# A change to a kernel

A Trainium2 kernel in raw Bass. Each change is traced through the code before it is run; then its result is given, and at the end why.

## The inputs

From the reference program:

~~~python
kernel_name = 'mk_gnn_resnorm_d2_gnn_r32_375d34'
~~~

The reference program's inputs, by name, type and shape:

~~~text
x: float32 [3125, 256]
src: int32 [53125]
dst: int32 [53125]
edge_weight: float32 [53125]
L0_gnn_W_self: float32 [3, 256, 256]
L0_gnn_W_neigh: float32 [3, 256, 256]
L0_gnn_bias: float32 [3, 256]
~~~

## The kernel

This version passes the check below. Parts that the changes do not touch are left out, as marked.

~~~python
from contextlib import ExitStack
import concourse.bass as bass
from concourse import mybir
ALU = mybir.AluOpType
ACT = mybir.ActivationFunctionType
# ... lines 6 to 11 stand in the diff
E = 53125
LAYERS = 3
NP = 125
NT = N // NP
G5 = 5
NG = N // G5
GT = NG // NT
WIN = 128
ROWS = E // NP
KT = D // 128
LO = 2048.0
CHUNKS = (7, 6, 6, 6)
CW = max(CHUNKS)
STARTS = [sum(CHUNKS[:c]) for c in range(len(CHUNKS))]
BANKS = (4, 3, 3, 3, 3, 3, 3, 3)
BANK_STARTS = [sum(BANKS[:u]) for u in range(len(BANKS))]
# ... lines 28 to 36 stand in the diff
EPS = 1e-5
MAGIC = 12582912.0
HI_MAX = 60000.0
SLOTS = 3
def before(v, period, slots):
    if v >= slots:
        return v - slots
    last = (period - 1) - ((period - 1 - v) % slots)
    return last - period
def after(engine, sem, count):
    if isinstance(count, int) and count <= 0:
        return
    engine.wait_ge(sem, count)
# ... lines 50 to 65 left out
def build(nc, x, pairs, dst, heads, ew, w_self, w_neigh, bias, bias_cols, out, feat_t, g_feat, g_matrix):
    with ExitStack() as ctx:
# ... lines 68 to 77 left out
        hot_mem = sb("hot", [128, 4 * NP * CW], F16)
        hot = hot_mem[:, :].rearrange("p (r s n) -> p r s n", r=2, s=2)
# ... lines 80 to 84 left out
        ident = sb("ident", [128, 128], F32)
# ... lines 86 to 89 left out
        rest_t = sb("rest", [128, 2 * D], F32)
        h_sb = sb("h", [NP, 2, D], F32)
        rest = rest_t[0:NP, :].rearrange("p (r f) -> p r f", r=2)
# ... lines 93 to 96 left out
        small = sb("small", [NP, 64], F32)
        general = sb("general", [1, 1], I32)
        ramp = early[:, 0:NP * CW].rearrange("p (v n) -> p v n", n=CW)
        key_src = early[:, NP * CW:NP * CW + NG]
        key_dst = early[:, NP * CW + NG:NP * CW + 2 * NG]
# ... lines 102 to 104 left out
        w1 = late[:, 0:KT * D].rearrange("p (k n) -> p k n", k=KT)
        bias_row = late[0:NP, KT * D:KT * D + D]
        ramp_d = late[:, 768:768 + D]
# ... lines 108 to 123 left out
        x_turned = area(11072, G5, KT * NP, counts_mem_wide[:, :].bitcast(F32))
        rest_all = area(12352, NT, D)
        lo_scale = tmp[:, 18752:18752 + D]
        work = hot_mem[:, :].bitcast(F32)
# ... lines 128 to 139 stand in the diff
        mix = ps("mix", [128, 512])
        built = [turn[1], mix]
        msg = [own[1], agg[0], own[0], agg[1]]
        rows_in, heads_in = sem("rows_in"), sem("heads_in")
        found_in, win_in, win_w_in = sem("found_in"), sem("win_in"), sem("win_w_in")
        bias_in, bias_row_in, wn_in, ws_in = sem("bias_in"), sem("bias_row_in"), sem("wn_in"), sem("ws_in")
        feat_loaded = [sem(f"feat_loaded{q}") for q in range(G5)]
        x_turned_stored = [sem(f"x_turned_stored{q}") for q in range(G5)]
# ... lines 148 to 154 left out
        hot_ok, summed, kept = sem("hot_ok"), sem("summed"), sem("kept")
        xt_kept, feat_read = sem("xt_kept"), sem("feat_read")
# ... lines 157 to 159 left out
        h_turned, ht_kept = sem("h_turned"), sem("ht_kept")
        late_ok, edges_ok, edges_turned, factor_ok, scattered, w1_ok = (
            sem("late_ok"), sem("edges_ok"), sem("edges_turned"), sem("factor_ok"), sem("scattered"), sem("w1_ok"))
        xb_ok, var_ok, root_ok, mixed, out_ok = (
            sem("xb_ok"), sem("var_ok"), sem("root_ok"), sem("mixed"), sem("out_ok"))
# ... lines 165 to 167 left out
        var2_ok, root2_ok, res_ok = sem("var2_ok"), sem("root2_ok"), sem("res_ok")
        x_tiles = x.rearrange("(r p b) f -> r p b f", r=G5, p=NP)
        out_tiles = out.rearrange("(r p b) f -> r p b f", r=G5, p=NP)
        self_w = w_self.rearrange("l (k p) n -> l p k n", p=128)
# ... lines 172 to 177 stand in the diff
            return feat_out[:, q, 0:KT * NP].rearrange("p (k n) -> p k n", k=KT)
        per_row = [len([b for b in range(G5) if b % SLOTS == q]) for q in range(SLOTS)]
        def nth(n, j, b):
            if b < 0:
# ... lines 182 to 218 left out
        @block.sync
        def _(sp):
            sp.dma_start(heads_i, heads.rearrange("(a r) -> a r", a=1).broadcast_to([NP, ROWS])
                         ).then_inc(heads_in, 16)
# ... lines 223 to 234 stand in the diff
                        for q in range(G5 if j == 0 else 0):
                            sp.wait_ge(x_turned_stored[q], 16 * G5)
                    elif n % 2 == 0:
                        for q in range(SLOTS):
                            sp.wait_ge(feat_stored[q], 16 * per_row[q] * (G5 * (layer - 1) + j + 1))
                    for b in range(G5):
                        q, slot = b % SLOTS, feat_in[:, b % SLOTS, :]
                        if n % 2 == 0:
                            q, slot = b, wide_slot(b)
                            if j > 0:
                                sp.wait_ge(feat_read, NT * n + G5 * (j - 1) + b + 1)
                            elif b < SLOTS:
                                sp.wait_ge(feat_read, NT * n + before(b, G5, SLOTS) + 1)
                            else:
                                out_q = (2, 0)[b - SLOTS]
                                sp.wait_ge(feat_stored[out_q], 16 * per_row[out_q] * G5 * layer)
                        elif j == 0 and b < SLOTS:
                            sp.wait_ge(feat_read, NT * n - G5 + b + 1)
                        else:
                            sp.wait_ge(feat_read, NT * n + G5 * j + before(b, G5, SLOTS) + 1)
                        sp.dma_start(slot[:, 0:KT * NP], feat_t[layer, G5 * j + b]).then_inc(feat_loaded[q], 16)
                        if n == 5:
                            if j == 0 and b < SLOTS:
                                sp.wait_ge(feat_read, NT * n)
                                sp.wait_ge(feat_stored[b], 16 * per_row[b] * G5 * (LAYERS - 1))
# ... lines 260 to 264 left out
            for layer in range(LAYERS):
                if layer:
                    load_features(layer, 2 * layer)
                    sp.wait_ge(feat_read, 2 * NT * layer)
                    sp.dma_start(ws[:, :, :], self_w[layer]).then_inc(ws_in, 16)
                load_features(layer, 2 * layer + 1)
                if layer + 1 < LAYERS:
                    sp.wait_ge(feat_read if layer else msg_ok, NT * (2 * layer + 1))
                    sp.dma_start(wn[:, :, :], neigh_w[layer + 1]).then_inc(wn_in, 16)
        @block.gpsimd
        def _(pool):
            nc.gpsimd.memset(ident[:, :], 0.0).then_inc(pool_step, 1)
# ... lines 277 to 300 left out
            def see_tile(layer, j, b):
                at = 2 * (NT * layer + G5 * j + b)
                pool.wait_ge(hi_ok, NT * layer + G5 * j + b + 1)
                pool.wait_ge(range_seen, at + 2)
                tile = messages[:, G5 * j + b, 0:D]
                nc.gpsimd.tensor_tensor(square[:, :], tile, tile, ALU.mult).then_inc(range_seen, 1)
                pool.wait_ge(range_seen, at + 3)
                nc.gpsimd.tensor_tensor(squares[:, :], squares[:, :], square[:, :], ALU.add).then_inc(range_seen, 1)
# ... lines 309 to 313 left out
            nc.gpsimd.memset(lo_scale, LO).then_inc(pool_step, 1)
            pool.wait_ge(pool_step, 2)
            def low(j):
                for b in range(G5):
                    pool.wait_ge(rest_ok, G5 * j + b + 1)
                    nc.gpsimd.tensor_tensor(messages[:, G5 * j + b, D:2 * D], rest_all[:, G5 * j + b, :], lo_scale,
                                            ALU.mult).then_inc(lo_ok, 1)
            rows(pool, low)
            see_range(0)
            pool.wait_ge(hot_ok, NC_ROW * G5)
# ... lines 324 to 327 left out
            pool.dma_start(bias_row, bias[LAYERS - 1:LAYERS, :].broadcast_to([NP, D])).then_inc(bias_row_in, 16)
            see_range(1)
            pool.wait_ge(bias_row_in, 16)
            def store_out(j, b):
                j, b = (j - 1, b + G5) if b < 0 else (j, b)
                pool.wait_ge(res_ok, G5 * j + b + 1)
                pool.dma_start(out_tiles[j, :, b, :], res_sb[:, b % 2, :]).then_inc(out_stored[b % 2], 16)
            def add_bias(j):
                for b in range(G5):
                    q = b % SLOTS
# ... lines 338 to 347 stand in the diff
            nc.gpsimd.memset(square[:, :], 0.0).then_inc(special_done, 1)
            def general_path():
                nc.gpsimd.iota(g_ramp, pattern=[[1, N]], base=0, channel_multiplier=0,
# ... lines 351 to 356 left out
                with pool.Fori(0, ROWS) as r:
# ... lines 358 to 377 left out
        def _(pe):
            pe.wait_ge(constants, 3)
            pe.wait_ge(wn_in, 16)
            def first_messages(j):
                def message(j, b):
                    j, b = (j - 1, b + G5) if b < 0 else (j, b)
                    pe.wait_ge(xt_kept, G5 * j + b + 1)
                    after(pe, rest_ok, G5 * j + before(b, G5, 4) + 1)
                    for k in range(KT):
                        ins = nc.tensor.matmul(msg[b % 4][0:NP, 0:D], halves(x_turned[:, b, :])[:, k, :],
                                               wn[:, k, :], start=(k == 0), stop=(k == KT - 1))
                    ins.then_inc(msg_ok, 1)
                for b in range(G5):
                    pe.wait_ge(feat_loaded[b], 16 * loaded(0, j, b))
                    after(pe, xt_kept, G5 * j + before(b, G5, 2) + 1)
                    for k in range(KT):
                        ins = nc.tensor.transpose(turn[b % 2][:, k * NP:(k + 1) * NP],
                                                  wide_slot(b)[0:NP, k * 128:(k + 1) * 128],
                                                  ident[0:NP, 0:NP])
                    ins.then_inc(feat_read, 1)
# ... lines 398 to 406 left out
            pe.wait_ge(xt_kept, NT)
            for bank, keys in ((own, vc), (turn, vd)):
                for t in range(5):
                    to = bank[t // 4][:, WIN * (t % 4):WIN * (t % 4) + NP]
                    ins = nc.tensor.transpose(to, keys[:, t, :], ident[0:NP, 0:NP])
            ins.then_inc(keys_turned, 1)
            pe.wait_ge(keys_kept, 4)
            def count(j, b, g):
                k = max(k for k in range(NB_TILE) if BANK_STARTS[k] <= g)
                u, at = b * NB_TILE + k, (g - BANK_STARTS[k]) * NP
                if g in STARTS:
                    pe.wait_ge(hot_ok, NC_ROW * j + b * len(CHUNKS) + STARTS.index(g) + 1)
# ... lines 419 to 423 left out
                ins = nc.tensor.matmul(built[u % 2][0:NP, at:at + NP], one[0], one[1],
                                       start=True, stop=True)
                if at == (BANKS[k] - 1) * NP:
                    ins.then_inc(summed, 1)
            for b in range(G5):
                for g in range(GT):
                    count(0, b, g)
            def turn_h(layer, j, b):
                t = NT * layer + G5 * j + b
                pe.wait_ge(h_ok, t + 1)
# ... lines 434 to 440 stand in the diff
                def mix_h(j, b):
                    t = G5 * j + b
                    pe.wait_ge(ht_kept, 2 * NT + t + 1)
                    after(pe, out_ok, t)
                    for k in range(KT):
                        ins = nc.tensor.matmul(mix[0:NP, 0:D], ut_sb[:, b % G5 % 2, k, :], w1[:, k, :],
                                               start=(k == 0), stop=(k == KT - 1))
                    ins.then_inc(mixed, 1)
                def turn_edges():
                    pe.wait_ge(edges_ok, 1)
                    for q, window in enumerate((win_w, win_s, win_j)):
                        ins = nc.tensor.transpose(turn[1][:, q * GW:(q + 1) * GW], window[0:GW, :],
                                                  ident[0:GW, 0:GW])
# ... lines 454 to 462 stand in the diff
                        tile = NT * layer + G5 * j + b
                        lagged = not (isinstance(j, int) and j == 0 and b == 0)
                        read, base = (own_read, 0) if layer == 2 else (h_ok, NT * layer)
                        after(pe, read, base + G5 * j + before(b, G5, 3) + 1)
                        if build:
                            pe.wait_ge(kept, NB_ROW * (j + 1))
                        g = 0
                        for q in range(NT):
                            if not lagged and q in (0, 4):
                                pe.wait_ge(lo_ok, NT * (layer + 1) - (3 if q == 0 else 0))
                            ins = nc.tensor.matmul(agg[b % 3][0:NP, :], counts[:, G5 * q + b, bass.ds(j * NP, NP)],
                                                   messages[:, q, :], start=(q == 0), stop=(q == NT - 1))
                            if q == NT - 1:
                                ins.then_inc(agg_ok, 1)
                            if q == 6:
                                pe.wait_ge(feat_loaded[b % SLOTS], 16 * loaded(n, j, b))
                                after(pe, read, base + G5 * j + before(b, G5, 2) + 1)
                                for k in range(KT):
# ... lines 481 to 497 stand in the diff
                if layer == 0:
                    row(0, build=True)
                    with pe.Fori(1, G5 - 1) as j:
                        row(j, build=True)
                    pe.wait_ge(kept, NB_ROW * G5)
                    row(G5 - 1)
                elif layer == 1:
                    row(0)
                    with pe.Fori(1, 3) as j:
                        row(j)
                    row(3, edges=True, scattering=True)
                    row(4, scattering=True)
# ... lines 510 to 515 stand in the diff
                    turn_h(2, G5, -1)
                    mix_h(G5, -1)
            def messages_of(layer):
                n = 2 * layer
                pe.wait_ge(wn_in, 16 * (layer + 1))
                def row(j):
                    first = isinstance(j, int) and j == 0
                    for b in range(G5):
                        if first and b == 0:
                            pe.wait_ge(h_ok, NT * layer - 1)
                        if first and b == 2:
                            turn_h(layer - 1, G5, -1)
                        pe.wait_ge(feat_loaded[b], 16 * loaded(n, j, b))
                        after(pe, rest_ok, NT * layer + G5 * j + before(b, G5, 4) + 1)
                        for k in range(KT):
                            ins = nc.tensor.matmul(msg[b % 4][0:NP, 0:D], halves(wide_slot(b))[:, k, :],
                                                   wn[:, k, :], start=(k == 0), stop=(k == KT - 1))
                        ins.then_inc(feat_read, 1)
                rows(pe, row)
            aggregate(0)
# ... lines 536 to 542 stand in the diff
                with pe.Fori(0, ROWS) as r:
                    pe.wait_ge(g_key_ok, r + 1)
                    nc.tensor.transpose(turn[0][0:NP, 0:NP], g_keys, ident[0:NP, 0:NP]).then_inc(g_keys_t, 1)
                pe.wait_ge(g_in, 32)
                banks = agg + own + turn + [mix]
                for layer in range(LAYERS):
                    with pe.Fori(0, ROWS) as r:
# ... lines 550 to 557 left out
                    with pe.Fori(0, NT) as t:
                        at = t + (NT * layer + 1)
                        pe.wait_ge(g_tile_in, at * 32)
                        pe.wait_ge(g_mean_ok, at)
                        for q, side in enumerate((g_h, g_mean)):
                            for k in range(KT):
                                ins = nc.tensor.transpose(agg[0][:, (2 * q + k) * NP:(2 * q + k + 1) * NP],
                                                          side[:, k * 128:(k + 1) * 128], ident[0:NP, 0:NP])
                        ins.then_inc(g_turned, 1)
                        pe.wait_ge(g_kept, at if layer < 2 else t * 2 + (2 * NT + 1))
                        for q in range(4):
                            ins = nc.tensor.matmul(own[0][0:NP, 0:D], g_t[:, q, :], (ws, wn)[q // 2][:, q % 2, :],
                                                   start=(q == 0), stop=(q == 3))
                        ins.then_inc(g_prod, 1)
                        if layer == 2:
                            pe.wait_ge(g_unit, t + 1)
                            for k in range(KT):
                                ins = nc.tensor.transpose(agg[0][:, k * NP:(k + 1) * NP],
                                                          g_mean[:, k * 128:(k + 1) * 128], ident[0:NP, 0:NP])
                            ins.then_inc(g_turned, 1)
                            pe.wait_ge(g_kept, t * 2 + (2 * NT + 2))
                            for k in range(KT):
                                ins = nc.tensor.matmul(own[1][0:NP, 0:D], g_t[:, k, :], w1[:, k, :],
                                                       start=(k == 0), stop=(k == 1))
                            ins.then_inc(g_prod, 1)
            if_general(pe, general_path)
        @block.scalar
        def _(act):
            act.dma_start(rows_a, dst[0:E].rearrange("(p n) -> p n", n=ROWS)).then_inc(rows_in, 16)
            act.dma_start(rows_b, dst[1:E + 1].rearrange("(p n) -> p n", n=ROWS)).then_inc(rows_in, 16)
            def hi_of(layer, j, b):
                nc.scalar.activation(messages[:, G5 * j + b, 0:D], msg[b % 4][0:NP, 0:D], ACT.Copy).then_inc(hi_ok, 1)
            def first_row(j):
# ... lines 591 to 594 left out
                for b in range(G5):
                    tile = G5 * j + b
                    act.wait_ge(feat_read, tile + 1)
                    after(act, x_turned_stored[b], 16 * j)
                    after(act, msg_ok, tile - G5 + 1)
                    nc.scalar.activation(x_turned[:, b, :], turn[b % 2][:, 0:KT * NP],
# ... lines 601 to 608 stand in the diff
                first_row(j)
            hi(G5, -1)
            act.wait_ge(keys_turned, 1)
            for bank, keys in ((own, key_src), (turn, key_dst)):
                nc.scalar.activation(keys[:, 0:4 * NP].rearrange("p (t g) -> p t g", t=4),
                                     bank[0][:, :].rearrange("p (t g) -> p t g", g=WIN)[:, :, 0:NP],
                                     ACT.Copy).then_inc(keys_kept, 1)
                nc.scalar.activation(keys[:, 4 * NP:NG], bank[1][:, 0:NP], ACT.Copy).then_inc(keys_kept, 1)
# ... lines 617 to 619 left out
            for b in range(G5):
                act.wait_ge(x_turned_stored[b], 16 * G5)
            def keep_counts(j, b, units):
                for u in units:
                    m = BANKS[u]
                    act.wait_ge(summed, NB_ROW * j + b * NB_TILE + u + 1)
                    nc.scalar.activation(counts[:, :, bass.ds(j * NP + b * GT + BANK_STARTS[u], m)],
                                         built[u % 2][0:NP, 0:m * NP].rearrange(
                                             "p (m k) -> p k m", m=m), ACT.Copy).then_inc(kept, 1)
            for b in range(G5):
                keep_counts(0, b, range(NB_TILE))
            def keep_h(layer, j, b):
                j, b = (j - 1, b + G5) if b < 0 else (j, b)
                q, t = b % SLOTS, NT * layer + G5 * j + b
                act.wait_ge(h_turned, t + 1)
                after(act, feat_stored[q], 16 * (nth(layer, j, b) - 1))
                for k in range(KT):
                    ins = nc.scalar.activation(out_slot(q)[:, k, :], turn[0][:, k * NP:(k + 1) * NP], ACT.Relu,
                                               bias=bias_t[:, layer, k:k + 1])
                ins.then_inc(ht_kept, 1)
                act.wait_ge(ht_kept, t + 1)
# ... lines 641 to 655 left out
            def keep_hi(layer):
                act.wait_ge(agg_ok, NT * layer)
                act.wait_ge(range_seen, 2 * NT * layer + 2)
                def row(j):
                    for b in range(G5):
                        act.wait_ge(feat_read, 2 * NT * layer + G5 * j + b + 1)
# ... lines 662 to 666 left out
            def keep_row(j):
                for b in range(G5):
                    if not (isinstance(j, int) and j == 0 and b == 0):
                        keep_h(1, j, b - 1)
            keep_row(0)
            with act.Fori(1, 3) as j:
                keep_row(j)
            act.wait_ge(edges_turned, 1)
            nc.scalar.activation(turned, turn[1][:, 0:3 * GW].rearrange("p (q g) -> p q g", q=3),
# ... lines 676 to 705 stand in the diff
                act.wait_ge(g_zeroed, 1)
                for half in range(2):
                    act.dma_start(g_matrix.rearrange("(p n) a -> p (n a)", n=1024)[:, half * 512:half * 512 + 512],
                                  g_zero[0:64, :]).then_inc(g_cleared, 16)
                act.wait_ge(g_cleared, 32)
                with act.Fori(0, ROWS) as r:
                    act.dma_start(g_pair, pairs[bass.ds(r * NP, NP), :]).then_inc(g_pair_in, 16)
                    act.dma_start(g_w, ew[bass.ds(r * NP, NP)].rearrange("(p a) -> p a", a=1)).then_inc(g_w_in, 16)
                    act.wait_ge(g_scat, r * 16 + 16)
                act.dma_start(w1, g_matrix.rearrange("(k p n) a -> p k (n a)", k=KT, p=128)).then_inc(g_in, 16)
                for layer in range(LAYERS):
                    with act.Fori(0, ROWS) as r:
                        act.dma_start(g_pair, pairs[bass.ds(r * NP, NP), :]).then_inc(g_pair_in, 16)
# ... lines 719 to 722 left out
                    to = out if layer == LAYERS - 1 else g_feat[layer]
                    with act.Fori(0, NT) as t:
                        act.dma_start(g_h, feat[bass.ds(t * NP, NP), :]).then_inc(g_tile_in, 16)
                        act.dma_start(g_x, x[bass.ds(t * NP, NP), :]).then_inc(g_tile_in, 16)
                        for q in range(2 if layer == 2 else 1):
                            act.wait_ge(g_turned, t + (NT * layer + 1) if layer < 2 else t * 2 + (2 * NT + 1 + q))
                            n = 4 if q == 0 else 2
                            nc.scalar.activation(g_t[:, 0:n, :],
                                                 agg[0][:, 0:n * NP].rearrange("p (q n) -> p q n", q=n),
                                                 ACT.Copy).then_inc(g_kept, 1)
# ... lines 733 to 737 left out
                        act.dma_start(to[bass.ds(t * NP, NP), :], g_st).then_inc(g_stored, 16)
# ... lines 739 to 742 left out
        def _(dve):
# ... lines 744 to 758 left out
            def first_rest(j, b):
                tile = G5 * j + b
                dve.wait_ge(hi_ok, tile + 1)
                v.tensor_tensor(rest_all[:, tile, :], msg[b % 4][0:NP, 0:D], messages[:, tile, 0:D],
                                ALU.subtract).then_inc(rest_ok, 1)
# ... lines 764 to 775 left out
            def split(layer, tile, b):
                dve.wait_ge(hi_ok, NT * layer + tile + 1)
                after(dve, lo_ok, NT * layer + tile - b + before(b, G5, 2) + 1)
                v.tensor_tensor(rest[:, b % 2, :], msg[b % 4][0:NP, 0:D], messages[:, tile, 0:D],
                                ALU.subtract).then_inc(rest_ok, 1)
                dve.wait_ge(rest_ok, NT * layer + tile + 1)
                v.tensor_scalar(messages[:, tile, D:2 * D], rest[:, b % 2, :], LO, None, ALU.mult).then_inc(lo_ok, 1)
# ... lines 783 to 810 left out
            step(v.scalar_tensor_tensor(out=vd, in0=vd, scalar=5.0, in1=jd, op0=ALU.mult, op1=ALU.add))
            step(v.scalar_tensor_tensor(out=vd, in0=vb, scalar=25.0, in1=vd, op0=ALU.mult, op1=ALU.add))
            step(v.scalar_tensor_tensor(out=vd, in0=vd, scalar=1.0, in1=va, op0=ALU.add, op1=ALU.mult))
            v.tensor_scalar(vd, vd, 1.0, None, ALU.subtract).then_inc(keys_ok, 1)
            step(v.scalar_tensor_tensor(out=slot_j, in0=jd, scalar=1.0, in1=va, op0=ALU.add, op1=ALU.mult))
            step(v.tensor_copy(win_s[:, :], f_src[:, 0, :]))
            step(v.tensor_scalar(win_j[:, :], slot_j[:, 0, :], 1.0, None, ALU.subtract))
            dve.wait_ge(keys_kept, 4)
# ... lines 819 to 839 stand in the diff
                                        op0=ALU.is_gt, op1=ALU.mult))
            step.done()
# ... lines 842 to 861 stand in the diff
            step.end_rows(2 * G5)
            dve.wait_ge(summed, NB_ROW * G5)
            dve.wait_ge(late_ok, 2)
            step(v.memset(win_k, 0.0))
            step(v.tensor_scalar(win_v, win_j[0:GW, :], 0.0, None, ALU.is_ge))
            step(v.scalar_tensor_tensor(out=win_v, in0=win_s[0:GW, :], scalar=float(D), in1=win_v,
                                        op0=ALU.is_lt, op1=ALU.mult))
            step(v.scalar_tensor_tensor(out=win_q, in0=win_s[0:GW, :], scalar=5.0, in1=win_j[0:GW, :],
                                        op0=ALU.mult, op1=ALU.add))
            step(v.scalar_tensor_tensor(out=win_k[:, 0:WIN], in0=win_q, scalar=1.0, in1=win_v,
                                        op0=ALU.add, op1=ALU.mult))
            step.done()
            split_rows(1)
            def last_use(i):
                mine = win_k[:, bass.ds(i, NL)].unsqueeze(2).broadcast_to([GW, NL, WIN])
                theirs = win_k[:, 0:WIN].unsqueeze(1).broadcast_to([GW, NL, WIN])
                step(v.tensor_tensor(same, mine, theirs, ALU.is_equal))
                step(v.tensor_tensor(same, same, slot_no.unsqueeze(1).broadcast_to([GW, NL, WIN]), ALU.mult))
# ... lines 880 to 887 stand in the diff
                    last_use((G5 * j + b) * NL)
                    make_h(1, j, b).then_inc(h_ok, 1)
            row1(0)
            with dve.Fori(1, 3) as j:
                row1(j)
            step.base += 3 * 5 * G5
            step.start, step.k = step.base, 0
            step(v.tensor_tensor(last[:, 0:WIN], last[:, 0:WIN], slot_no, ALU.is_equal))
            step(v.scalar_tensor_tensor(out=last[:, 0:WIN], in0=win_k[:, 0:WIN], scalar=0.5, in1=last[:, 0:WIN],
# ... lines 897 to 913 stand in the diff
                step(v.bn_stats(small[:, at:at + 6], value))
                v.memset(small[:, 60:61], 0.0)
                v.bn_aggr(small[:, at + 6:at + 8], small[:, at:at + 6]).then_inc(var, 1)
                dve.wait_ge(root, t + 1)
                step(v.reciprocal(small[:, at + 9:at + 10], small[:, at + 8:at + 9]))
            def nth2(j, b):
                return (3, 2)[b % 2] * j + b // 2 + 1
            def finish(j, b):
                j, b = (j - 1, b + G5) if b < 0 else (j, b)
                t = G5 * j + b
# ... lines 924 to 930 stand in the diff
            def row2(j):
                step.row(j, 7 * G5)
# ... lines 933 to 948 stand in the diff
            step.base, step.k = step.base + 5 * 7 * G5 - 2, 0
            step.start = step.base
            dve.wait_ge(range_seen, 2 * NT * LAYERS + 2)
            step(v.tensor_reduce(small[:, 42:43], squares[:, :], AX.X, ALU.add))
            step(v.tensor_scalar(small[:, 42:43], small[:, 42:43], HI_MAX * HI_MAX, None, ALU.is_lt))
            step(v.scalar_tensor_tensor(out=small[:, 43:44], in0=small[:, 41:42], scalar=1.0,
                                        in1=small[:, 42:43], op0=ALU.add, op1=ALU.subtract))
            step(v.tensor_reduce(small[:, 44:45], degree[:, :], AX.X, ALU.add))
            v.memset(small[:, 45:46], 1.0).then_inc(checks_ok, 1)
            dve.wait_ge(checked, 1)
            step(v.tensor_scalar(small[0:1, 46:47], turn[1][0:1, 1:2], float(E), None, ALU.not_equal))
            step(v.tensor_scalar(small[0:1, 47:48], turn[1][0:1, 0:1], 0.0, None, ALU.is_gt))
            step(v.tensor_tensor(small[0:1, 46:47], small[0:1, 46:47], small[0:1, 47:48], ALU.max))
            v.tensor_copy(general[0:1, 0:1], small[0:1, 46:47]).then_inc(general_ok, 1)
            finish(G5, -1)
            def general_path():
                dve.wait_ge(g_const, 3)
                one = Steps(dve, g_step)
                one(v.tensor_copy(g_c[:, 0:1], g_part))
                one(v.tensor_scalar(g_later, g_ramp[:, 0:NP], g_c[:, 0:1], None, ALU.is_gt))
                one.done()
                per = 7
                with dve.Fori(0, ROWS) as r:
# ... lines 972 to 975 left out
                    one(v.tensor_tensor(g_c[:, 3:4], g_c[:, 3:4], g_c[:, 4:5], ALU.mult))
# ... lines 977 to 980 left out
                    v.tensor_scalar(g_keys, g_zero[:, 0:NP], g_c[:, 5:6], None, ALU.add).then_inc(g_key_ok, 1)
# ... lines 982 to 985 left out
                    v.scalar_tensor_tensor(out=g_c[:, 10:11], in0=g_c[:, 6:7], scalar=float(D * D), in1=g_c[:, 5:6],
                                           op0=ALU.mult, op1=ALU.add).then_inc(g_step2, 1)
                    dve.wait_ge(g_step2, r + 1)
                    v.tensor_scalar(g_idx, g_c[:, 10:11], float(D * D), None, ALU.add).then_inc(g_idx_ok, 1)
# ... lines 990 to 999 left out
                for layer in range(LAYERS):
                    one(v.memset(g_sum, 0.0))
                    one.done()
                    with dve.Fori(0, ROWS) as r:
# ... lines 1004 to 1007 left out
                        v.tensor_scalar(g_hot, g_ramp, g_c[:, 1:2], None, ALU.is_equal).then_inc(g_hot_ok, 1)
                        banks = agg + own + turn + [mix]
                        for t in range(NT):
                            dve.wait_ge(g_summed, r * NT + (layer * ROWS * NT + t + 1))
                            v.tensor_tensor(g_sum[:, t, :], g_sum[:, t, :], banks[t % len(banks)][0:NP, 0:D + 1],
                                            ALU.add).then_inc(g_added, 1)
# ... lines 1014 to 1017 left out
                    with dve.Fori(0, NT) as t:
                        one.row(t, per)
                        at = t + (NT * layer + 1)
                        degrees = g_sum[:, t, D:D + 1]
                        one(v.tensor_scalar(g_c[:, 2:3], degrees, 1.0, None, ALU.max))
                        one(v.reciprocal(g_c[:, 3:4], g_c[:, 2:3]))
                        v.tensor_scalar(g_mean, g_sum[:, t, 0:D], g_c[:, 3:4], None, ALU.mult).then_inc(g_mean_ok, 1)
                        dve.wait_ge(g_prod, at if layer < 2 else t * 2 + (2 * NT + 1))
# ... lines 1026 to 1028 left out
                        else:
                            dve.wait_ge(g_tile_in, at * 32)
# ... lines 1031 to 1044 left out
def kernel(x, src, dst, edge_weight, L0_gnn_W_self, L0_gnn_W_neigh, L0_gnn_bias):
# ... lines 1046 to 1066 left out
    feat_t = nc.dram_tensor("feat_t", (LAYERS, NT, 128, KT * NP), F32, kind="Internal").ap()
    g_feat = [nc.dram_tensor(f"g_feat{q}", (N, D), F32, kind="Internal").ap() for q in range(LAYERS - 1)]
    g_matrix = nc.dram_tensor("g_matrix", (D * D, 1), F32, kind="Internal").ap()
    build(nc, *args, out, feat_t, g_feat, g_matrix)
    return run(nc, [arrays], core_ids=[0]).results[0]["out"]
~~~

## The check

Each version is built for the chip and then run in the instruction-level simulator with its race detector on. The run must end, and the outputs must be finite and agree with the reference within bounds. A version can fail by a data race, a semaphore race, a deadlock, NaN or inf, wrong values, a read of memory that it has not written, or a refusal by the build. The simulator fills memory that was never written with NaN and refuses most reads of bytes that still belong to an earlier tile. The race detector takes semaphore waits and drains, with what follows from them, as order. Queue order serves between TensorE's matmuls and transposes, except in the row-tile case below; on another engine it does not order a compute instruction's write after an earlier compute instruction's read, whatever the distance. It also counts as data races, when nothing orders them, two engines on one PSUM bank and 32-partition quadrant, reads included; two matmuls from different row tiles of one tiling mode into one bank and quadrant; and two Pool instructions in which different Q7 cores both read or both write the same 16 partitions, the cores being counted from each operand's start partition. A wait on an engine's compute instruction covers its earlier compute instructions. Most reads of SBUF or PSUM bytes last written under another tensor's name are refused, padding included.

## Change 1, to the kernel above

~~~diff
--- before.py
+++ after.py
@@ -6,6 +6,7 @@
 AX = mybir.AxisListType
 F32 = mybir.dt.float32
 F16 = mybir.dt.float16
+BF16 = mybir.dt.bfloat16
 I32 = mybir.dt.int32
 N = 3125
 D = 256
@@ -28,9 +29,10 @@
 NB_TILE = len(BANKS)
 NB_ROW = G5 * NB_TILE
 NC_ROW = G5 * len(CHUNKS)
-HEAD = 8
-EARLY_BANKS = 2
+BUILD_SUMS = 22
+EARLY_BANKS = 4
 GW = 56
+GH = GW // 2
 GS = 7
 NL = 9
 LW = 15 * NL
@@ -128,12 +130,13 @@
         same = hot_mem[0:GW, 0:NL * WIN].rearrange("p (i n) -> p i n", n=WIN)
         win_k, last = hot_mem[0:GW, 1152:1152 + LW], hot_mem[0:GW, 1288:1288 + LW]
         win_v, win_q = work[0:GW, 712:712 + WIN], work[0:GW, 840:840 + WIN]
-        factor = work[:, 712:712 + 2 * D].rearrange("p (q f) -> p q f", q=2)
-        turned = work[:, 1224:1224 + 3 * GW].rearrange("p (q g) -> p q g", q=3)
-        hot_j = work[:, 1392:1392 + 5 * GW].rearrange("p (g j) -> p g j", j=5)
+        factor = work[:, 712:712 + D].bitcast(BF16).rearrange("p (q f) -> p q f", q=2)
+        turned = work[:, 968:968 + 3 * GW].rearrange("p (q g) -> p q g", q=3)
+        hot_j = work[:, 1136:1136 + 5 * GW // 2].bitcast(BF16).rearrange("p (g j) -> p g j", j=5)
+        parts = hot_mem[:, 2552:2552 + 15 * GW].bitcast(BF16).rearrange("p (q g j) -> p q g j", q=3, j=5)
+        part = work[:, 1696:1696 + GW // 2].bitcast(BF16)
         ut_sb = work[:, 0:2 * D].rearrange("p (q k n) -> p q k n", q=2, k=KT)[:, :, :, 0:NP]
         res_sb = work[0:NP, 512:512 + 2 * D].rearrange("p (q f) -> p q f", q=2)
-        agg_sb = rest
         agg = [ps(f"agg{q}", [128, 512]) for q in range(3)]
         own = [ps(f"own{q}", [128, 512]) for q in range(2)]
         turn = [ps(f"turn{q}", [128, 512]) for q in range(2)]
@@ -172,6 +175,8 @@
         neigh_w = w_neigh.rearrange("l (k p) n -> l p k n", p=128)
         def wide_slot(q):
             return feat_in[:, q, :] if q < SLOTS else feat_out[:, (2, 0)[q - SLOTS], :]
+        def h_of(layer, b):
+            return rest[:, 1, :] if layer == 2 and b % G5 == 4 else h_sb[:, b % G5 % 2, :]
         def halves(slot):
             return slot[:, 0:KT * NP].rearrange("p (k n) -> p k n", k=KT)
         def out_slot(q):
@@ -223,12 +228,19 @@
             sp.dma_start(bias_t[:, :, :], bias_cols).then_inc(bias_in, 16)
             sp.dma_start(wn[:, :, :], neigh_w[0]).then_inc(wn_in, 16)
             sp.dma_start(ws[:, :, :], self_w[0]).then_inc(ws_in, 16)
-            def load_x(j):
+            def load_x(j, b):
+                after(sp, feat_read, G5 * j + b - G5 + 1)
+                sp.dma_start(wide_slot(b)[0:NP, :], x_tiles[j, :, b, :]).then_inc(feat_loaded[b], 16)
+            def store_x(j):
                 for b in range(G5):
-                    after(sp, feat_read, G5 * j + b - G5 + 1)
-                    sp.dma_start(wide_slot(b)[0:NP, :], x_tiles[j, :, b, :]).then_inc(feat_loaded[b], 16)
+                    sp.wait_ge(xt_kept, G5 * j + b + 1)
+                    sp.dma_start(feat_t[0, G5 * j + b], x_turned[:, b, :]).then_inc(x_turned_stored[b], 16)
+                    if j + 1 < G5:
+                        load_x(j + 1, b)
+            for b in range(G5):
+                load_x(0, b)
             for j in range(G5):
-                load_x(j)
+                store_x(j)
             def load_features(layer, n):
                 def load(j):
                     if n == 1:
@@ -338,10 +350,11 @@
                     pool.wait_ge(x_loaded[q], 16 * nth(0, j, b))
                     nc.gpsimd.tensor_tensor(feat_out[0:NP, q, :], feat_out[0:NP, q, :], bias_row,
                                             ALU.add).then_inc(xb_ok, 1)
-                    if not (isinstance(j, int) and b == 0):
-                        store_out(j, b - 1)
+                    if not (isinstance(j, int) and b < 2):
+                        store_out(j, b - 2)
                     see_tile(2, j, b)
             rows(pool, add_bias)
+            store_out(G5, -2)
             store_out(G5, -1)
             pool.wait_ge(out_stored[0], 16 * 15)
             pool.wait_ge(out_stored[1], 16 * 10)
@@ -434,7 +447,7 @@
                 after(pe, ht_kept, t)
                 for k in range(KT):
                     ins = nc.tensor.transpose(turn[0][:, k * NP:(k + 1) * NP],
-                                              h_sb[:, b % G5 % 2, k * 128:(k + 1) * 128], ident[0:NP, 0:NP])
+                                              h_of(layer, b)[:, k * 128:(k + 1) * 128], ident[0:NP, 0:NP])
                 ins.then_inc(h_turned, 1)
             def aggregate(layer):
                 n = 2 * layer + 1
@@ -454,9 +467,12 @@
                     ins.then_inc(edges_turned, 1)
                 def scatter(g):
                     pe.wait_ge(factor_ok, g + 1)
+                    if g == GH:
+                        pe.wait_ge(w1_ok, 2)
                     for k, bank in enumerate((mix, turn[1])):
-                        ins = nc.tensor.matmul(bank[:, 5 * g:5 * g + 5], factor[:, g % 2, k * 128:(k + 1) * 128],
-                                               hot_j[:, g, :], start=True, stop=True)
+                        to = bank[:, 0:3 * 5 * GH].rearrange("p (q c) -> p q c", q=3)[:, :, 5 * (g % GH):5 * (g % GH) + 5]
+                        ins = nc.tensor.matmul(to, factor[:, g % 2, k * 128:(k + 1) * 128],
+                                               parts[:, :, g, :], start=True, stop=True)
                     ins.then_inc(scattered, 1)
                 def row(j, build=False, edges=False, scattering=False):
                     for b in range(G5):
@@ -481,17 +497,17 @@
                                     ins = nc.tensor.matmul(own[b % 2][0:NP, 0:D], halves(feat_in[:, b % SLOTS, :])[:, k, :],
                                                            ws[:, k, :], start=(k == 0), stop=(k == KT - 1))
                                 ins.then_inc(feat_read, 1)
-                            if q == 12 and lagged:
+                            if q == (18 if layer == 2 else 12) and lagged:
                                 turn_h(layer, j, b - 1)
-                            if q == 20 and layer == 2 and lagged:
-                                mix_h(j, b - 1)
+                            if q == 10 and layer == 2 and not (isinstance(j, int) and j == 0 and b < 2):
+                                mix_h(j, b - 2)
                             if q == 16 and edges and b == 0:
                                 turn_edges()
                             if scattering and q >= 10 and q % 2 == 0 and (q - 10) // 2 < GS and not (j == 3 and b == 0):
                                 first = (G5 * (j - 3) + b - 1) * GS
                                 if first < GW:
                                     scatter(first + (q - 10) // 2)
-                            while build and q >= HEAD and g * (NT - HEAD) < (q - HEAD + 1) * GT:
+                            while build and g < GT and g * BUILD_SUMS < (q + 1) * GT:
                                 count(j + 1, b, g)
                                 g += 1
                 pe.wait_ge(ws_in, 16 * (layer + 1))
@@ -510,6 +526,7 @@
                 else:
                     rows(pe, row)
                 if layer == 2:
+                    mix_h(G5, -2)
                     pe.wait_ge(checks_ok, 1)
                     nc.tensor.matmul(turn[1][0:1, 0:2], small[:, 45:46], small[:, 43:45], start=True, stop=True
                                      ).then_inc(checked, 1)
@@ -536,7 +553,7 @@
             messages_of(1)
             aggregate(1)
             messages_of(2)
-            pe.wait_ge(w1_ok, 2)
+            pe.wait_ge(w1_ok, 4)
             aggregate(2)
             def general_path():
                 pe.wait_ge(g_const, 3)
@@ -601,8 +618,6 @@
                                          ACT.Copy).then_inc(xt_kept, 1)
                     if not (isinstance(j, int) and b == 0):
                         hi(j, b - 1)
-                    act.wait_ge(xt_kept, tile + 1)
-                    act.dma_start(feat_t[0, tile], x_turned[:, b, :]).then_inc(x_turned_stored[b], 16)
                 return hi
             hi = first_row(0)
             with act.Fori(1, G5) as j:
@@ -676,30 +691,24 @@
                                  ACT.Copy).then_inc(act_step, 1)
             keep_row(3)
             keep_row(4)
-            act.wait_ge(scattered, GW)
-            for k, bank in enumerate((mix, turn[1])):
-                nc.scalar.activation(w1[:, k, :], bank[:, 0:D], ACT.Copy).then_inc(w1_ok, 1)
             keep_hi(2)
-            def finish_ut(j, b):
-                j, b = (j - 1, b + G5) if b < 0 else (j, b)
-                t = G5 * j + b
-                act.wait_ge(h_turned, 2 * NT + t + 1)
-                after(act, mixed, G5 * j + before(b, G5, 2) + 1)
-                nc.scalar.activation(ut_sb[:, b % 2, :, :],
-                                     turn[0][:, 0:KT * NP].rearrange("p (k n) -> p k n", k=KT),
-                                     ACT.Copy).then_inc(ht_kept, 1)
-                act.wait_ge(var2_ok, t + 1)
-                nc.scalar.activation(small[:, 20:21], small[:, 19:20], ACT.Sqrt, bias=small[:, 40:41]
-                                     ).then_inc(root2_ok, 1)
+            def root(to, at, ok, count):
+                act.wait_ge(ok, count)
+                nc.scalar.activation(small[:, at + 1:at + 2], small[:, at:at + 1], ACT.Sqrt, bias=small[:, 40:41]
+                                     ).then_inc(to, 1)
             def row(j):
                 for b in range(G5):
+                    t = G5 * j + b
+                    root(root_ok, 7, var_ok, t + 1)
+                    act.wait_ge(h_turned, 2 * NT + t + 1)
+                    after(act, mixed, G5 * j + before(b, G5, 2) + 1)
+                    nc.scalar.activation(ut_sb[:, b % 2, :, :],
+                                         turn[0][:, 0:KT * NP].rearrange("p (k n) -> p k n", k=KT),
+                                         ACT.Copy).then_inc(ht_kept, 1)
                     if not (isinstance(j, int) and b == 0):
-                        finish_ut(j, b - 1)
-                    act.wait_ge(var_ok, G5 * j + b + 1)
-                    nc.scalar.activation(small[:, 8:9], small[:, 7:8], ACT.Sqrt, bias=small[:, 40:41]
-                                         ).then_inc(root_ok, 1)
+                        root(root2_ok, 19, var2_ok, t)
             rows(act, row)
-            finish_ut(G5, -1)
+            root(root2_ok, 19, var2_ok, NT)
             def general_path():
                 act.dma_start(g_bias, bias.rearrange("(a l) d -> a (l d)", a=1).broadcast_to([NP, LAYERS * D])
                               ).then_inc(g_in, 16)
@@ -819,21 +828,21 @@
             def degree_of(t, j):
                 step(v.tensor_scalar(no_use, slot_j[:, t, :], float(j + 1), 0.0, ALU.is_equal, ALU.add,
                                      accum_out=degree[:, G5 * t + j:G5 * t + j + 1]))
-            def make_hot(j, b, degrees=False):
-                for c, n in enumerate(CHUNKS):
-                    w = b * len(CHUNKS) + c
-                    after(dve, summed, NB_ROW * j + 2 * (w - 2) + 2)
-                    for q, keys in enumerate((key_src, key_dst)):
-                        ins = v.tensor_tensor(
-                            hot[:, w % 2, q, 0:NP * n].rearrange("p (v n) -> p v n", n=n), ramp[:, :, 0:n],
-                            keys[:, bass.ds(j * NP + b * GT + STARTS[c], n)].unsqueeze(1).broadcast_to([128, NP, n]),
-                            ALU.is_equal)
-                    ins.then_inc(hot_ok, 1)
-                    if degrees:
-                        for i in range(c, G5, len(CHUNKS)):
-                            degree_of(b, i)
-            for b in range(G5):
-                make_hot(0, b, degrees=True)
+            def make_hot(j, w, degrees=False):
+                b, c = divmod(w, len(CHUNKS))
+                n = CHUNKS[c]
+                after(dve, summed, NB_ROW * j + 2 * (w - 2) + 2)
+                for q, keys in enumerate((key_src, key_dst)):
+                    ins = v.tensor_tensor(
+                        hot[:, w % 2, q, 0:NP * n].rearrange("p (v n) -> p v n", n=n), ramp[:, :, 0:n],
+                        keys[:, bass.ds(j * NP + b * GT + STARTS[c], n)].unsqueeze(1).broadcast_to([128, NP, n]),
+                        ALU.is_equal)
+                ins.then_inc(hot_ok, 1)
+                if degrees:
+                    for i in range(c, G5, len(CHUNKS)):
+                        degree_of(b, i)
+            for w in range(NC_ROW):
+                make_hot(0, w, degrees=True)
             step(v.tensor_scalar(inv_deg[:, :], degree[:, :], 1.0, None, ALU.max))
             step(v.reciprocal(inv_deg[:, :], inv_deg[:, :]))
             step(v.scalar_tensor_tensor(out=inv_deg[:, :], in0=degree[:, :], scalar=0.0, in1=inv_deg[:, :],
@@ -842,20 +851,28 @@
             def make_h(layer, j, b):
                 t = NT * layer + G5 * j + b
                 dve.wait_ge(agg_ok, t + 1)
-                step(v.tensor_scalar(agg_sb[:, b % 2, :], agg[b % 3][0:NP, D:2 * D], 1.0 / LO, None, ALU.mult))
-                step(v.tensor_tensor(agg_sb[:, b % 2, :], agg_sb[:, b % 2, :], agg[b % 3][0:NP, 0:D], ALU.add))
+                agg_sb = rest[:, 0, :]
+                step(v.tensor_scalar(agg_sb, agg[b % 3][0:NP, D:2 * D], 1.0 / LO, None, ALU.mult))
+                step(v.tensor_tensor(agg_sb, agg_sb, agg[b % 3][0:NP, 0:D], ALU.add))
                 after(dve, h_turned, NT * layer + G5 * j + before(b, G5, 2) + 1)
-                return v.scalar_tensor_tensor(out=h_sb[:, b % 2, :], in0=agg_sb[:, b % 2, :],
+                return v.scalar_tensor_tensor(out=h_of(layer, b), in0=agg_sb,
                                               scalar=inv_deg[:, bass.ds(G5 * j + b, 1)], in1=own[b % 2][0:NP, 0:D],
                                               op0=ALU.mult, op1=ALU.add)
-            def row0(j):
+            def row0(j, last=False):
                 step.row(j, 2 * G5)
                 for b in range(G5):
-                    make_hot(j + 1, b)
+                    for w in range(4 * b + 2, 4 * b + 6):
+                        if w < NC_ROW:
+                            make_hot(j + 1, w)
+                        elif not last:
+                            make_hot(j + 2, w - NC_ROW)
                     make_h(0, j, b).then_inc(h_ok, 1)
+            for w in range(2):
+                make_hot(1, w)
             row0(0)
-            with dve.Fori(1, G5 - 1) as j:
+            with dve.Fori(1, G5 - 2) as j:
                 row0(j)
+            row0(G5 - 2, last=True)
             step.row(G5 - 1, 2 * G5)
             for b in range(G5):
                 make_h(0, G5 - 1, b).then_inc(h_ok, 1)
@@ -880,8 +897,8 @@
                 step(v.tensor_reduce(last[:, bass.ds(i, NL)], same, AX.X, ALU.max))
             def make_factor(g):
                 after(dve, scattered, g - 1)
-                v.tensor_scalar(factor[:, g % 2, :], ramp_d, turned[:, 1, g:g + 1], turned[:, 0, g:g + 1],
-                                ALU.is_equal, ALU.mult).then_inc(factor_ok, 1)
+                v.tensor_scalar(factor[:, g % 2, :], ramp_d, turned[:, 1, g:g + 1], None,
+                                ALU.is_equal).then_inc(factor_ok, 1)
             def row1(j):
                 step.row(j, 5 * G5)
                 for b in range(G5):
@@ -897,17 +914,33 @@
                                         op0=ALU.is_gt, op1=ALU.mult))
             dve.wait_ge(win_w_in, 16)
             v.tensor_tensor(win_w[0:GW, :], win_w[0:GW, :], last[:, 0:WIN], ALU.mult).then_inc(edges_ok, 1)
+            def join_parts(half):
+                dve.wait_ge(scattered, GH * (half + 1))
+                n = min(5 * GH, D - half * 5 * GH)
+                for k, bank in enumerate((mix, turn[1])):
+                    v.tensor_reduce(w1[:, k, bass.ds(half * 5 * GH, n)],
+                                    bank[:, 0:3 * 5 * GH].rearrange("p (q c) -> p c q", q=3)[:, 0:n, :],
+                                    AX.X, ALU.add).then_inc(w1_ok, 1)
             for t in range(3 * G5, NT):
                 if t == 3 * G5 + 1:
                     dve.wait_ge(act_step, 1)
                     for j in range(5):
                         ins = v.tensor_scalar(hot_j[:, :, j], turned[:, 2, :], float(j), None, ALU.is_equal)
                     step(ins)
+                    for q in range(3):
+                        step(v.tensor_copy(part, turned[:, 0, :]))
+                        step(v.tensor_tensor(parts[:, q], hot_j,
+                                             part.unsqueeze(2).broadcast_to([128, GW, 5]), ALU.mult))
+                        if q < 2:
+                            step(v.tensor_tensor(turned[:, 0, :], turned[:, 0, :], part, ALU.subtract))
                 first = (t - 3 * G5 - 1) * GS
+                if first == GH:
+                    join_parts(0)
                 if 0 <= first < GW:
                     for g in range(first, first + GS):
                         make_factor(g)
                 make_h(1, t // G5, t % G5).then_inc(h_ok, 1)
+            join_parts(1)
             step.done()
             split_rows(2)
             def norm(value, at, t, var, root):
@@ -924,7 +957,7 @@
                 r = res_sb[:, b % 2, :]
                 dve.wait_ge(mixed, t + 1)
                 after(dve, out_stored[b % 2], 16 * (nth2(j, b) - 1))
-                v.tensor_tensor(r, h_sb[:, b % 2, :], mix[0:NP, 0:D], ALU.add).then_inc(out_ok, 1)
+                v.tensor_tensor(r, h_of(2, b), mix[0:NP, 0:D], ALU.add).then_inc(out_ok, 1)
                 dve.wait_ge(out_ok, t + 1)
                 norm(r, 12, t, var2_ok, root2_ok)
                 v.tensor_scalar(r, r, small[:, 18:19], small[:, 21:22], ALU.subtract, ALU.mult).then_inc(res_ok, 1)
@@ -933,16 +966,16 @@
                 if not isinstance(j, int):
                     step.start = step.start - 2
                 for b in range(G5):
-                    if not (isinstance(j, int) and b == 0):
-                        finish(j, b - 1)
                     t = G5 * j + b
                     make_h(2, j, b).then_inc(own_read, 1)
                     dve.wait_ge(own_read, t + 1)
-                    z = h_sb[:, b % 2, :]
+                    z = h_of(2, b)
                     dve.wait_ge(xb_ok, t + 1)
                     step(v.tensor_tensor(z, z, feat_out[0:NP, b % SLOTS, :], ALU.add))
                     norm(z, 0, t, var_ok, root_ok)
                     v.tensor_scalar(z, z, small[:, 6:7], small[:, 9:10], ALU.subtract, ALU.mult).then_inc(h_ok, 1)
+                    if not (isinstance(j, int) and b == 0):
+                        finish(j, b - 1)
             row2(0)
             with dve.Fori(1, G5) as j:
                 row2(j)
~~~

### Trace

1. Hunks in order.
- `BF16` is added. `HEAD` gives way to `BUILD_SUMS = 22`; `EARLY_BANKS` goes 2 to 4; `GH = 28`.
- `factor`, `turned` and `hot_j` are re-packed in `hot_mem`; `parts` and `part` are new; `agg_sb` leaves.
- `h_of` puts layer-2 tiles with b=4 in `rest[:, 1, :]`.
- SP gets the `feat_t[0]` stores (`x_turned_stored`) and interleaves the loads.
- Pool stores results two tiles late.
- PE: `turn_h` uses `h_of`; `scatter` writes a three-part strided output in `mix` and `turn[1]`; layer 2 runs `mix_h(b-2)` at q=10 and `turn_h(b-1)` at q=18; building starts at q=0; `mix_h(G5, -2)` is added before the `checks_ok` wait; `w1_ok` is awaited at 4.
- ACT loses the stores, the `w1` copies and `finish_ut`; its layer-2 row is reordered around `root`.
- DVE: `make_hot` goes by w and runs two ahead; `agg_sb` is one buffer; `join_parts` writes `w1`; `finish` moves behind the normalisation of the next tile.

2. Do the new areas in `hot_mem` overlap? It holds 3500 fp16 = 1750 words. `factor` takes words 712-968, `turned` 968-1136, `hot_j` 1136-1276, `parts` fp16 2552-3392 = words 1276-1696, `part` 1696-1724. They are disjoint and inside; `last` ends at fp16 1423 = word 712. The old `hot` readers are PE counts, and DVE waits `summed` at `NB_ROW * G5` before this phase. ACT writes `turned` after `edges_turned`, which follows those counts. Nothing here fails.

3. Are the scatter operands legal and ordered? Both are bf16 with fp32 PSUM output, 15 columns in three runs of 5, inside 420 columns of one bank. `start=True` clears bits, not data, as the Trainium skill's PSUM page states, so earlier columns stay. Three bf16 parts, each residue subtracted, carry an fp32 weight. For halves: `join_parts(0)` waits `scattered` 28 and reads both banks; `scatter(28)` holds at `pe.wait_ge(w1_ok, 2)`. DVE reaches `join_parts(0)` at t=20 (first=28), and group 27 runs in PE tile 19 from factors made at t=19. The second join takes n = min(140, 116) = 116, so columns 140-255 are filled. PE takes `w1` only after `w1_ok` 4.

4. SP: does the store/load interleave starve anyone? Store (j,b) waits `xt_kept` 5j+b+1; load (j+1,b) waits `feat_read` 5j+b+1. ACT tile (j,b) needs `x_turned_stored[b]` 16j, which is the store of row j-1, already issued. Row 0: five loads, then store 0, load (1,0), and so on. The last row only stores. The order holds.

5. Counts build. q=0 takes g=0,1 (22 < 25); g=24 needs 528 < 25(q+1), so q=21; all 25 are made. PE tile b needs chunks 4b..4b+3. DVE makes 4b and 4b+1 before `make_h(b-1)`, and 4b+2 after it, at `summed` for chunk 4b. g=13, the first group of chunk 4b+2, comes at q=11, and `make_h(b-1)` needs only agg of b-1, already complete. Row 0 starts from `make_hot(1, 0)` and `(1, 1)`; row 3 stops at w=19. Waits such as 40j-2 for w=0 name the last reader of that slot. The ACT lines that use `EARLY_BANKS` are left out; nothing printed goes wrong.

6. The single `agg_sb = rest[:, 0, :]`: does a write race an earlier read on DVE? `make_h(t+1)` waits `agg_ok`, and PE runs `turn_h(t)` inside tile t+1, which waited `h_ok` t+1. That closes it inside a row. At layer ends the b=4 tile used half 0 before as well; `split_rows` is left out, so that edge is not settled on printed lines.

7. `h_of` in layer 2: slot 0 serves b=0,2, slot 1 serves b=1,3, `rest[:, 1]` serves b=4. `finish(b-1)` follows the z of tile b, so two are live, and `finish` waits `out_ok` after its read of h, before `make_h` reuses the slot two tiles on. `ut_sb` slot 0 serves b=4 and then b=0; ACT waits `mixed` 5j there, and PE mixes 5j-1 at q=10 of tile 5j+1, before the turn of 5j at q=18. Middle trips are consistent. The step count per row stays 35, 33 in the first.

8. Middle tile of layer 2, dependence by dependence, t=12. DVE: `make_h(12)`, norm, `h_ok` 63, then `finish(11)`: `mixed` 12 comes in PE tile 13 at q=10, then `var2_ok` 12, then a wait for `root2_ok` 12. ACT tile 12: root, then `act.wait_ge(h_turned, 63)`, then the copy, then root2 for tile 11. `h_turned` 63 comes in PE tile 13 at q=18, which needs only `h_ok` 63, given before `finish`. So it moves, but root2 of tile t-1 now depends on the turn of tile t.

9. Last tile, t=24: who turns it? There is no tile 25, so PE does it after the row loop. The order there is `mix_h(G5, -2)`, then `pe.wait_ge(checks_ok, 1)`, the `checked` matmul, and only then `turn_h(2, G5, -1)`.
- DVE tile 24: z, `h_ok` 75, then `finish(4, 3)` with t=23. `mixed` 24 arrives through the new `mix_h(G5, -2)`. Then `norm(r, 12, t, var2_ok, root2_ok)` waits `root2_ok` >= 24.
- ACT tile 24: `root(root_ok, 7, var_ok, 25)` passes, then `act.wait_ge(h_turned, 2 * NT + t + 1)` = 75. Its 24th root2 stands after that wait.
- `h_turned` 75 comes only from `turn_h(2, G5, -1)`, behind `checks_ok`.
- `checks_ok` is incremented by `v.memset(small[:, 45:46], 1.0)`, after row2, hence behind `finish(23)`.
DVE waits on ACT, ACT on PE, PE on DVE. Does another increment help? `root2_ok` has 23 earlier increments, from t=1..23 in ACT's row; the closing `root(root2_ok, 19, var2_ok, NT)` lies after tile 24. None breaks the cycle.

10. Was this closed before? The old ACT ran `finish_ut(23)`, with its root2, before the root of tile 24, and copied the turned tile 24 outside the row, so `checks_ok` did not depend on it. The reorder creates the dependence.

11. Pool: `store_out(j, b - 2)` waits `res_ok` for b-2; `add_bias` for tile 24 needs only `res_ok` of 22. It neither helps nor adds to the cycle.

12. Weighing: the cycle of step 9 is met on every schedule at the last tile of layer 2. The unprinted `split_rows` edge is only a possibility and was there before. The forecast is a hang: `root2_ok` stays at 23, `h_turned` at 74 and `checks_ok` at 0.

Verdict before the run: it deadlocks (chance of passing: 4 in 100).

### Result

The version deadlocked.

~~~text
DeadlockException: Deadlock detected!
simulate(): machine quiescent with 10 timeline(s) still parked — deadlock:
  Core 0: PE waits for DVE, DVE waits for ACT, ACT waits for PE.
  The program has branches, so an instruction said to be still to come may never run.
  Core 0: PE is stuck at I-6323 (Matmult, kernel.py:531): checks_ok (Sem161) is 0 and must be >= 1. DVE I-10508 (Memset, kernel.py:990) would add 1, but comes 9 instructions after I-10492, where DVE is stuck.
  Core 0: DVE is stuck at I-10492 (Reciprocal, kernel.py:951): root2_ok (Sem167) is 23 and must be >= 24. ACT I-7986 (Activation, kernel.py:697) adds 1 on each pass of its loop, and ACT is stuck in that loop at I-8029; 5 more instructions would add to it.
  Core 0: ACT is stuck at I-8029 (EventSemaphore, just before kernel.py:705): h_turned (Sem148) is 74 and must be >= 75. PE I-6327 (Matmult, kernel.py:449) would add 1, but comes 3 instructions after I-6323, where PE is stuck.
  Core 0: PL is stuck at I-1160 (DMACopy, kernel.py:346): res_ok (Sem168) is 23 and must be >= 24. DVE I-10266 (TensorScalarPtr, kernel.py:963) adds 1 on each pass of its loop, and DVE is stuck in that loop at I-10492; 5 more instructions would add to it.
  Core 0: SP is stuck at I-11148 (EventSemaphore, just after kernel.py:273): barrier_Pool_Activation_PE_DVE_SP_release (Sem97) is 0 and must be >= 1. PL I-11151 (EventSemaphore) would add 4, but comes 53 instructions after I-1160, where PL is stuck.
~~~

## Trying a fix

Step 9 found this cycle: PE waits `checks_ok` 1, DVE `root2_ok` 24 and ACT `h_turned` 75, the stuck values being 0, 23 and 74. A repair must issue `turn_h(2, G5, -1)` before PE's `checks_ok` wait, which keeps ACT's new row order.

~~~diff
--- before.py
+++ after.py
@@ -528,8 +528,8 @@
                 if layer == 2:
                     mix_h(G5, -2)
+                    turn_h(2, G5, -1)
                     pe.wait_ge(checks_ok, 1)
                     nc.tensor.matmul(turn[1][0:1, 0:2], small[:, 45:46], small[:, 43:45], start=True, stop=True
                                      ).then_inc(checked, 1)
-                    turn_h(2, G5, -1)
                     mix_h(G5, -1)
             def messages_of(layer):
~~~

The moved turn needs `h_ok` 75, given before `finish(4, 3)`, and `ht_kept` 74. Then ACT copies tile 24 and gives `root2_ok` 24, so DVE reaches `checks_ok`. The turn writes `turn[0]`, the check `turn[1]`. `mix_h(G5, -1)` still precedes what `finish(G5, -1)` needs, and its `out_ok` 24 comes from `finish(4, 3)`. No count changes. The remaining risk is a race or wrong values that the hang hid; a pass is likely. Chance of passing: 83 in 100.

The patched version passed the check.

The run confirms that the cycle is gone and shows no second fault behind it; the patched version was not run on a chip. The patch cures the fault: PE's transpose of tile 24 needs nothing that `checks_ok` releases. It adds no needless order and gives up no part of the change. The "must" before the run is too strict: giving the second root of tile t-1 before ACT waits for `h_turned` of tile t would also break the cycle, at the price of part of ACT's new row order. `mix_h(G5, -1)` stays behind the `checked` matmul, harmlessly, since `finish(G5, -1)` comes later on DVE too.

## Why change 1 failed

The deciding rule is that each engine runs its own in-order stream and that the streams meet only at semaphores. It comes from the code and from the Trainium skill's architecture page; its page on debugging hangs lists unsatisfiable waits as a cause, so a chip would hang too. Before the change, `finish_ut(j, b - 1)` gave the second root of a tile before anything that needed the next tile's transpose.

The trace in hindsight. Step 9 decided it, and step 10 rightly names the old order.

Step 5 is false in "needs only agg of b-1": `make_h` also waits on `h_turned` for an earlier tile. PE gives that count before the aggregation of b-1 completes, so the conclusion holds.

Step 8 is false in "which needs only `h_ok` 63": `turn_h` also has `after(pe, ht_kept, t)`, here `ht_kept` 62. ACT's copy for tile 11 meets that, so the conclusion holds.

Step 11 is false in "needs only": `add_bias` also waits on `x_loaded[q]`. This does not touch the cycle.

Steps 5 and 6 left the unprinted `EARLY_BANKS` and `split_rows` lines open. The patched version keeps those buffers and passes the check, which settles them for the checker, not for the chip.

To carry over. When a wait is moved ahead of another increment inside a software-pipelined loop, trace the last iteration: check whether the operation that meets the wait was left to the epilogue, behind something that needs that increment.
